# A change to a kernel

A Trainium2 kernel in Tile. Each change is traced through the code before it is run; then its result is given, and at the end why.

## The reference

~~~python
import numpy as np
import jax
import jax.numpy as jnp
def _softmax(x, axis=-1):
    return jax.nn.softmax(x, axis=axis)
def _gelu(x):
    return jax.nn.gelu(x, approximate=True)
def _silu(x):
    return jax.nn.silu(x)
def _sigmoid(x):
    return jax.nn.sigmoid(x)
def _layernorm(x, axis=-1, eps=1e-05):
    m = jnp.mean(x, axis=axis, keepdims=True)
    v = jnp.var(x, axis=axis, keepdims=True)
    return (x - m) / jnp.sqrt(v + eps)
def _scatter_add(tgt, idx, src, axis=0):
    return tgt.at[idx].add(src)
def _segment_sum(src, seg, n):
    return jax.ops.segment_sum(src, seg, n)
kernel_name = 'mk_macaron_d1_jaxref_r4_16e6c2'
def setup_inputs(seed: int=0):
    np.random.seed(seed)
    _w = jnp.asarray
    def _L0_attn_setup():
        import jax, jax.numpy as jnp
        import numpy as np
        B, T, C = (4, 1024, 256)
        H = 16
        LS = 64
        EPS = 1e-06
        def rmsnorm(x, w):
            xf = x.astype(jnp.float32)
            y = xf * jax.lax.rsqrt(jnp.mean(xf * xf, axis=-1, keepdims=True) + EPS)
            return y.astype(x.dtype) * w
        key = jax.random.key(seed)
        k1, k2, k3 = jax.random.split(key, 3)
        x = jax.random.normal(k1, (B, T, C), dtype=jnp.float32)
        w_qkv = jax.random.normal(k2, (C, 3 * C), dtype=jnp.float32) * (1.0 / np.sqrt(C))
        ln_w = jnp.ones((C,), dtype=jnp.float32)
        w_proj = jax.random.normal(k3, (C, C), dtype=jnp.float32) * (1.0 / np.sqrt(C))
        return {'x': x, 'w_qkv': w_qkv, 'ln_w': ln_w, 'w_proj': w_proj}
    _L0_attn_in = _L0_attn_setup()
    def _L0_ffn_setup():
        import jax, jax.numpy as jnp
        import numpy as np
        B, S, H = (4, 512, 256)
        E, K = (8, 2)
        I_R, I_S = (4 * H, 8 * H)
        CAP_FACTOR = 1.25
        SCALE = 1.0
        key = jax.random.key(seed)
        ks = jax.random.split(key, 9)
        std = 0.02
        return {'x': jax.random.normal(ks[0], (B, S, H), jnp.float32), 'router_w': std * jax.random.normal(ks[1], (E, H), jnp.float32), 'rg': std * jax.random.normal(ks[2], (E, H, I_R), jnp.float32), 'ru': std * jax.random.normal(ks[3], (E, H, I_R), jnp.float32), 'rd': std * jax.random.normal(ks[4], (E, I_R, H), jnp.float32), 'sg': std * jax.random.normal(ks[5], (H, I_S), jnp.float32), 'su': std * jax.random.normal(ks[6], (H, I_S), jnp.float32), 'sd': std * jax.random.normal(ks[7], (I_S, H), jnp.float32)}
    _L0_ffn_in = _L0_ffn_setup()
    _d = {'L0_attn_x': _L0_attn_in['x'], 'L0_attn_w_qkv': _L0_attn_in['w_qkv'], 'L0_attn_ln_w': _L0_attn_in['ln_w'], 'L0_attn_w_proj': _L0_attn_in['w_proj'], 'L0_ffn_router_w': _L0_ffn_in['router_w'], 'L0_ffn_rg': _L0_ffn_in['rg'], 'L0_ffn_ru': _L0_ffn_in['ru'], 'L0_ffn_rd': _L0_ffn_in['rd'], 'L0_ffn_sg': _L0_ffn_in['sg'], 'L0_ffn_su': _L0_ffn_in['su'], 'L0_ffn_sd': _L0_ffn_in['sd']}
    _x0 = _d['L0_attn_x']
    _d['L0_attn_x'] = jax.random.normal(jax.random.fold_in(jax.random.key(seed), 1), (2, 2048, 256), dtype=_x0.dtype)
    del _x0
    return _d
def reference(L0_attn_x, L0_attn_w_qkv, L0_attn_ln_w, L0_attn_w_proj, L0_ffn_router_w, L0_ffn_rg, L0_ffn_ru, L0_ffn_rd, L0_ffn_sg, L0_ffn_su, L0_ffn_sd):
    def _L0_attn_ref(x, w_qkv, ln_w, w_proj):
        import jax, jax.numpy as jnp
        import numpy as np
        B, T, C = (4, 1024, 256)
        H = 16
        LS = 64
        EPS = 1e-06
        def rmsnorm(x, w):
            xf = x.astype(jnp.float32)
            y = xf * jax.lax.rsqrt(jnp.mean(xf * xf, axis=-1, keepdims=True) + EPS)
            return y.astype(x.dtype) * w
        Bx, Tx, Cx = x.shape
        ng = Tx // LS
        hd = Cx // H
        xg = x.reshape(Bx, ng, LS, Cx)
        qkv = jnp.einsum('bglc,cd->bgld', xg, w_qkv)
        q, k, v = jnp.split(qkv, 3, axis=-1)
        q = rmsnorm(q, ln_w)
        k = rmsnorm(k, ln_w)
        q = q.reshape(Bx, ng, LS, H, hd).transpose(0, 1, 3, 2, 4)
        k = k.reshape(Bx, ng, LS, H, hd).transpose(0, 1, 3, 2, 4)
        v = v.reshape(Bx, ng, LS, H, hd).transpose(0, 1, 3, 2, 4)
        scale = 1.0 / np.sqrt(hd)
        att = jnp.einsum('bghqd,bghkd->bghqk', q, k) * scale
        causal = jnp.tril(jnp.ones((LS, LS), dtype=bool))
        att = jnp.where(causal, att, -jnp.finfo(att.dtype).max)
        att = jax.nn.softmax(att, axis=-1)
        y = jnp.einsum('bghqk,bghkd->bghqd', att, v)
        y = y.transpose(0, 1, 3, 2, 4).reshape(Bx, Tx, Cx)
        return jnp.einsum('btc,cd->btd', y, w_proj)
    def _L0_ffn_ref(x, router_w, rg, ru, rd, sg, su, sd):
        import jax, jax.numpy as jnp
        import numpy as np
        B, S, H = (4, 512, 256)
        E, K = (8, 2)
        I_R, I_S = (4 * H, 8 * H)
        CAP_FACTOR = 1.25
        SCALE = 1.0
        b, s, h = x.shape
        T = b * s
        capacity = max(int(CAP_FACTOR * T / E), 1)
        xf = x.reshape(T, h)
        eps = jnp.finfo(x.dtype).eps
        xn = xf * jax.lax.rsqrt(jnp.mean(xf * xf, axis=-1, keepdims=True) + eps)
        logits = xn @ router_w.T
        probs = jax.nn.softmax(logits, axis=-1)
        topk_p, topk_i = jax.lax.top_k(probs, K)
        rw = topk_p / jnp.sum(topk_p, axis=-1, keepdims=True)
        one_hot = jax.nn.one_hot(topk_i, E, dtype=x.dtype)
        mask = one_hot.sum(1)
        wdense = (one_hot * rw[..., None]).sum(1)
        sel = mask.T.astype(bool)
        order = jnp.argsort(~sel, axis=1, stable=True)
        dispatch = order[:, :capacity]
        count = sel.sum(axis=1)
        valid = (jnp.arange(capacity)[None, :] < count[:, None]).astype(x.dtype)
        xg = xf[dispatch]
        gate = jax.nn.silu(jnp.einsum('ech,ehi->eci', xg, rg))
        up = jnp.einsum('ech,ehi->eci', xg, ru)
        eout = jnp.einsum('eci,eih->ech', gate * up, rd)
        w = jnp.take_along_axis(wdense.T, dispatch, axis=1)
        contrib = eout * (w * valid)[..., None]
        routed = jnp.zeros_like(xf).at[dispatch.reshape(-1)].add(contrib.reshape(-1, h))
        shared = jax.nn.silu(x @ sg) * (x @ su) @ sd
        return shared + SCALE * routed.reshape(b, s, h)
    x = L0_attn_x
    x = x + 0.5 * _L0_ffn_ref(_layernorm(x, axis=-1), L0_ffn_router_w, L0_ffn_rg, L0_ffn_ru, L0_ffn_rd, L0_ffn_sg, L0_ffn_su, L0_ffn_sd)
    x = x + _L0_attn_ref(_layernorm(x, axis=-1), L0_attn_w_qkv, L0_attn_ln_w, L0_attn_w_proj)
    x = x + 0.5 * _L0_ffn_ref(_layernorm(x, axis=-1), L0_ffn_router_w, L0_ffn_rg, L0_ffn_ru, L0_ffn_rd, L0_ffn_sg, L0_ffn_su, L0_ffn_sd)
    return x
_drawn_inputs = setup_inputs
def setup_inputs(seed=0):
    import zlib
    import numpy as np
    out = dict(_drawn_inputs(seed))
    spreads = {'L0_attn_ln_w': (1.0, 0.2)}
    factors = {'L0_ffn_router_w': 3.758, 'L0_ffn_rg': 3.293, 'L0_ffn_ru': 3.254, 'L0_ffn_rd': 3.248}
    for name, (base, spread) in spreads.items():
        noise = np.random.default_rng([zlib.crc32(name.encode()), seed]).standard_normal(out[name].shape)
        drawn = base * np.exp(spread * noise) if base else spread * noise
        out[name] = jnp.asarray(drawn.astype(out[name].dtype))
    for name, factor in factors.items():
        out[name] = (out[name] * factor).astype(out[name].dtype)
    return out
~~~

## The kernel

This version passes the check below.

~~~python
from contextlib import ExitStack
import concourse.bass as bass
import concourse.tile as tile
from concourse import mybir
from concourse._compat import with_exitstack
from concourse.masks import make_identity
F32 = mybir.dt.float32
F32R = mybir.dt.float32r
F16 = mybir.dt.float16
BF16 = mybir.dt.bfloat16
I32 = mybir.dt.int32
U32 = mybir.dt.uint32
AF = mybir.ActivationFunctionType
ALU = mybir.AluOpType
AX = mybir.AxisListType
PSUM = bass.MemoryType.PSUM
DRAM = bass.MemoryType.DRAM
P = 128
H = 256
T = 4096
NB = 8
BT = 512
E = 8
CAP = 640
IR = 1024
IS = 2048
LN_EPS = 1e-5
RMS_EPS = 1.1920929e-07
SUBS = ((0, 384), (384, 256))
TERMS = ((0, 0), (0, 1), (1, 0))
class Net:
    def __init__(self, ctx, tc, ins):
        self.ctx = ctx
        self.tc = tc
        self.nc = tc.nc
        self.ins = ins
        nc = self.nc
        pool = lambda name, bufs, **k: ctx.enter_context(tc.tile_pool(name=name, bufs=bufs, **k))
        self.cst = pool("cst", 1)
        self.wsh = pool("wsh", 1)
        self.tok = pool("tok", 2)
        self.sm = pool("sm", 2)
        self.dr = pool("dr", 1, space=DRAM)
        self.ps_gu = pool("ps_gu", 3, space=PSUM)
        c = self.cst
        self.ident = c.tile([P, P], F32, name="ident")
        make_identity(nc, self.ident)
        self.tri = c.tile([P, P], BF16, name="tri")
        nc.gpsimd.memset(self.tri, 1.0)
        nc.gpsimd.affine_select(
            out=self.tri, in_=self.tri, pattern=[[1, P]], compare_op=ALU.is_gt,
            fill=0.0, base=0, channel_multiplier=-1)
        self.ones = c.tile([P, P], BF16, name="ones")
        nc.gpsimd.memset(self.ones, 1.0)
        self.iota8 = c.tile([P, E], F32, name="iota8")
        for e in range(E):
            nc.gpsimd.memset(self.iota8[:, e:e + 1], float(e))
        self.mhalf = c.tile([P, 8], F32, name="mhalf")
        nc.gpsimd.memset(self.mhalf, -0.5)
    def phase(self, name, ntok, nout):
        ctx = ExitStack()
        tc = self.tc
        pool = lambda n, bufs, **k: ctx.enter_context(
            tc.tile_pool(name=f"{name}_{n}", bufs=bufs, reuse_waits="tile", **k))
        self.ntok = ntok
        self.xt = pool("xt", 2)
        self.hp = pool("hp", 2)
        self.raw = pool("raw", 2)
        self.at = pool("at", 1)
        self.ps_out = pool("po", nout, space=PSUM)
        self.ps_m = pool("pm", 5 - nout, space=PSUM)
        return ctx
    def split(self, hi, lo, src, eng="act"):
        nc = self.nc
        if eng == "act":
            nc.scalar.copy(hi, src)
        elif eng == "pool":
            nc.gpsimd.tensor_copy(hi, src)
        else:
            nc.vector.tensor_copy(hi, src)
        nc.vector.tensor_tensor(out=lo, in0=src, in1=hi.bitcast(F32), op=ALU.subtract)
    def load_router(self, router_w):
        nc = self.nc
        r = self.raw.tile([E, H], F32, name="rtr", tag="raw")
        nc.sync.dma_start(out=r, in_=router_w)
        self.rwt = self.cst.tile([P, 2, 2, E], F32R, name="rwt")
        p = self.ps_m.tile([P, 2, E], F32, name="prt", tag="m")
        for k in range(2):
            nc.tensor.transpose(p[:, k, :], r[:, k * P:(k + 1) * P], self.ident[:E, :E])
        self.split(self.rwt[:, 0], self.rwt[:, 1], p)
    def load_shared(self, sg, su, sd):
        nc = self.nc
        w = self.wsh
        self.sgu = w.tile([P, 16, 2, 2, 2, P], F32R, name="sgu")
        self.sdw = w.tile([P, 16, 2, H], F32R, name="sdw")
        for c in range(0, 16, 2):
            r = self.raw.tile([P, 2, 2, 2 * P], F32, name=f"rs{c}", tag="raw")
            for i, s in enumerate((sg, su)):
                nc.sync.dma_start(
                    out=r[:, i], in_=s[:, c * P:(c + 2) * P].rearrange("(k p) f -> p k f", p=P))
            for j in range(2):
                src = r[:, :, :, j * P:(j + 1) * P]
                self.split(self.sgu[:, c + j, 0], self.sgu[:, c + j, 1], src)
            r2 = self.raw.tile([P, 2, H], F32, name=f"rd{c}", tag="raw2")
            nc.sync.dma_start(out=r2, in_=sd[c * P:(c + 2) * P].rearrange("(k p) f -> p k f", p=P))
            self.split(self.sdw[:, c:c + 2, 0], self.sdw[:, c:c + 2, 1], r2)
    def layernorm(self, x, X):
        nc = self.nc
        st = self.sm.tile([P, 4, 6], F32, name="st", tag="st")
        mv = self.sm.tile([P, 4, 2], F32, name="mv", tag="mv")
        rstd = self.sm.tile([P, 4], F32, name="rstd", tag="rstd")
        for t in range(4):
            nc.vector.bn_stats(out=st[:, t, :], in_=x[:, t, :])
        for t in range(4):
            nc.vector.bn_aggr(out=mv[:, t, :], in_=st[:, t, :])
        ve = self.sm.tile([P, 4], F32, name="ve", tag="ve")
        nc.vector.tensor_scalar_add(ve, mv[:, :, 1], LN_EPS)
        nc.gpsimd.tensor_tensor(out=rstd, in0=ve, in1=self.mhalf[:, :4], op=ALU.pow)
        for t in range(4):
            nc.vector.tensor_scalar(
                out=X[:, t, :], in0=x[:, t, :], scalar1=mv[:, t, 0:1], scalar2=rstd[:, t:t + 1],
                op0=ALU.subtract, op1=ALU.mult)
        return mv, rstd
    def transpose_split(self, X, hi, lo, nt, off=0):
        nc = self.nc
        for k in range(2):
            p = self.ps_m.tile([P, nt * P], F32, name="ptx", tag="m")
            for t in range(nt):
                nc.tensor.transpose(p[:, t * P:(t + 1) * P], X[:, off + t, k * P:(k + 1) * P], self.ident)
            sl = slice(off * P, (off + nt) * P)
            self.split(hi[:, k, sl], lo[:, k, sl], p)
    def front(self, x):
        X = self.tok.tile([P, 4, H], F32, name="X", tag="X")
        mv, rstd = self.layernorm(x, X)
        hi = self.xt.tile([P, 2, self.ntok], F32R, name="xhi", tag="xhi")
        lo = self.xt.tile([P, 2, self.ntok], F32R, name="xlo", tag="xlo")
        self.transpose_split(X, hi, lo, 4)
        return X, mv, rstd, hi, lo
    def route_init(self, n):
        nc = self.nc
        c = self.cst
        R = {}
        R["gidx"] = c.tile([P, 32, 2], I32, name=f"gidx{n}")
        R["valid"] = c.tile([P, 32, 2], F32, name=f"valid{n}")
        R["dl"] = c.tile([P, 32], F32, name=f"dl{n}")
        R["w"] = c.tile([P, 32, 2], F32, name=f"wt{n}")
        R["run"] = c.tile([P, E], BF16, name=f"run{n}")
        nc.gpsimd.memset(R["run"], 0.0)
        R["xg"] = self.dr.tile([E * CAP, H], F32, name=f"xg{n}")
        R["eo"] = self.dr.tile([E * CAP, H], F32, name=f"eo{n}")
        R["acc"] = self.dr.tile([T, H], F32, name=f"acc{n}")
        return R
    def route(self, R, b, X, mv, rstd, hi, lo):
        nc = self.nc
        sm = self.sm
        js = slice(b * 4, b * 4 + 4)
        pl = self.ps_m.tile([P, 4, E], F32, name="pl", tag="m")
        for t in range(4):
            n = 0
            for k in range(2):
                for (a, w) in TERMS:
                    nc.tensor.matmul(
                        pl[:, t, :], lhsT=(hi, lo)[a][:, k, t * P:(t + 1) * P], rhs=self.rwt[:, w, k, :],
                        start=(n == 0), stop=(n == 5))
                    n += 1
        rs = sm.tile([P, 4], F32, name="rs", tag="rs")
        nc.vector.tensor_tensor(out=rs, in0=rstd, in1=rstd, op=ALU.mult)
        nc.vector.tensor_tensor(out=rs, in0=rs, in1=mv[:, :, 1], op=ALU.mult)
        nc.vector.tensor_scalar_add(rs, rs, RMS_EPS)
        nc.gpsimd.tensor_tensor(out=rs, in0=rs, in1=self.mhalf[:, :4], op=ALU.pow)
        L = sm.tile([P, 4, E], F32, name="L", tag="L")
        nc.vector.tensor_tensor(out=L, in0=pl, in1=rs.unsqueeze(2).to_broadcast([P, 4, E]), op=ALU.mult)
        mx = sm.tile([P, 4, E], F32, name="mx", tag="mx")
        ix = sm.tile([P, 4, E], U32, name="ix", tag="ix")
        for t in range(4):
            nc.vector.max(out=mx[:, t, :], in_=L[:, t, :])
            nc.vector.max_index(out=ix[:, t, :], in_max=mx[:, t, :], in_values=L[:, t, :])
        nc.vector.tensor_tensor(out=R["dl"][:, js], in0=mx[:, :, 1], in1=mx[:, :, 0], op=ALU.subtract)
        ef = sm.tile([P, 4, 2], F32, name="ef", tag="ef")
        nc.vector.tensor_copy(ef, ix[:, :, 0:2])
        oh = sm.tile([P, 4, 2, E], F32, name="oh", tag="oh")
        nc.vector.tensor_tensor(
            out=oh, in0=ef.unsqueeze(3).to_broadcast([P, 4, 2, E]),
            in1=self.iota8.unsqueeze(1).unsqueeze(1).to_broadcast([P, 4, 2, E]), op=ALU.is_equal)
        M = sm.tile([P, 4, E], BF16, name="M", tag="M")
        nc.vector.tensor_tensor(out=M, in0=oh[:, :, 0, :], in1=oh[:, :, 1, :], op=ALU.add)
        C = sm.tile([P, 4, E], BF16, name="C", tag="C")
        nc.vector.tensor_copy(C[:, 0, :], R["run"])
        for t in range(3):
            nc.vector.tensor_tensor(out=C[:, t + 1, :], in0=C[:, t, :], in1=M[:, t, :], op=ALU.add)
        nc.vector.tensor_tensor(out=R["run"], in0=C[:, 3, :], in1=M[:, 3, :], op=ALU.add)
        pp = self.ps_m.tile([P, 4, E], F32, name="pp", tag="m")
        nc.tensor.matmul(pp, lhsT=self.tri, rhs=M, start=True, stop=False)
        nc.tensor.matmul(pp, lhsT=self.ones, rhs=C, start=False, stop=True)
        pk = sm.tile([P, 4, 2, E], F32, name="pk", tag="pk")
        nc.vector.tensor_tensor(
            out=pk, in0=oh, in1=pp.unsqueeze(2).to_broadcast([P, 4, 2, E]), op=ALU.mult)
        pos = sm.tile([P, 4, 2], F32, name="pos", tag="pos")
        nc.vector.tensor_reduce(out=pos, in_=pk, axis=AX.X, op=ALU.add)
        va = R["valid"][:, js, :]
        nc.vector.tensor_scalar(out=va, in0=pos, scalar1=float(CAP), scalar2=None, op0=ALU.is_lt)
        nc.vector.tensor_scalar_min(pos, pos, float(CAP - 1))
        gf = sm.tile([P, 4, 2], F32, name="gf", tag="gf")
        nc.vector.scalar_tensor_tensor(
            out=gf, in0=ef, scalar=float(CAP), in1=pos, op0=ALU.mult, op1=ALU.add)
        nc.vector.tensor_copy(R["gidx"][:, js, :], gf)
        df = sm.tile([P, 4, 2], F32, name="df", tag="df")
        nc.vector.tensor_scalar(out=df, in0=va, scalar1=-8192.0, scalar2=8192.0, op0=ALU.mult, op1=ALU.add)
        nc.vector.tensor_tensor(out=df, in0=df, in1=gf, op=ALU.add)
        di = sm.tile([P, 4, 2], I32, name="di", tag="di")
        nc.vector.tensor_copy(di, df)
        for t in range(4):
            for k in range(2):
                nc.gpsimd.indirect_dma_start(
                    out=R["xg"][:, :],
                    out_offset=bass.IndirectOffsetOnAxis(ap=di[:, t, k:k + 1], axis=0),
                    in_=X[:, t, :], in_offset=None, bounds_check=E * CAP - 1, oob_is_err=False)
    def route_weights(self, R):
        nc = self.nc
        w = R["w"]
        e = self.sm.tile([P, 32], F32, name="we", tag="we")
        s = self.sm.tile([P, 32], F32, name="ws", tag="ws")
        nc.scalar.activation(e, R["dl"], AF.Exp)
        nc.vector.tensor_scalar_add(s, e, 1.0)
        nc.vector.reciprocal(s, s)
        nc.vector.tensor_scalar_mul(s, s, 0.5)
        nc.vector.tensor_copy(w[:, :, 0], s)
        nc.vector.tensor_tensor(out=w[:, :, 1], in0=s, in1=e, op=ALU.mult)
        nc.vector.tensor_tensor(out=w, in0=w, in1=R["valid"], op=ALU.mult)
    def gate_up(self, wc, hi, lo, t0, n, h):
        nc = self.nc
        ps = []
        for i in range(2):
            p = self.ps_gu.tile([P, n], F32, name="pgu", tag="gu")
            j = 0
            for k in range(2):
                for (w, a) in TERMS:
                    nc.tensor.matmul(
                        p, lhsT=wc[:, w, i, k, :], rhs=(hi, lo)[a][:, k, t0:t0 + n],
                        start=(j == 0), stop=(j == 5))
                    j += 1
            ps.append(p)
        s = self.hp.tile([P, BT], F32, name="sl", tag="sl")
        nc.scalar.activation(s[:, :n], ps[0], AF.Silu)
        nc.vector.tensor_tensor(out=s[:, :n], in0=s[:, :n], in1=ps[1], op=ALU.mult)
        self.split(h[0][:, t0:t0 + n], h[1][:, t0:t0 + n], s[:, :n])
    def down(self, outs, nt, h, wd, c, nch):
        nc = self.nc
        for t in range(nt):
            o = outs[t // 2][:, (t % 2) * H:(t % 2 + 1) * H]
            for j, (a, w) in enumerate(TERMS):
                nc.tensor.matmul(
                    o, lhsT=h[a][:, t * P:(t + 1) * P], rhs=wd[:, w, :],
                    start=(c == 0 and j == 0 and t % 2 == 0), stop=(c == nch - 1 and j == 2),
                    skip_group_check=True)
    def hbuf(self):
        hh = self.hp.tile([P, self.ntok], F32R, name="hh", tag="hh")
        hl = self.hp.tile([P, self.ntok], F32R, name="hl", tag="hl")
        return hh, hl
    def shared(self, R, b, x, hi, lo):
        nc = self.nc
        outs = [self.ps_out.tile([P, BT], F32, name="po", tag="po") for _ in range(2)]
        for c in range(16):
            h = self.hbuf()
            self.gate_up(self.sgu[:, c], hi, lo, 0, BT, h)
            self.down(outs, 4, h, self.sdw[:, c], c, 16)
        for i in range(2):
            nc.vector.scalar_tensor_tensor(
                out=x[:, 2 * i:2 * i + 2, :], in0=outs[i].rearrange("p (t f) -> p t f", f=H), scalar=0.5,
                in1=x[:, 2 * i:2 * i + 2, :], op0=ALU.mult, op1=ALU.add)
        nc.sync.dma_start(
            out=R["acc"][b * BT:(b + 1) * BT].rearrange("(t p) f -> p t f", p=P), in_=x)
    def experts(self, R, rg, ru, rd):
        nc = self.nc
        for e in range(E):
            xe = self.raw.tile([P, 5, H], F32, name="xe", tag="xe")
            nc.sync.dma_start(out=xe, in_=R["xg"][e * CAP:(e + 1) * CAP].rearrange("(t p) f -> p t f", p=P))
            hi = self.xt.tile([P, 2, self.ntok], F32R, name="xhi", tag="xhi")
            lo = self.xt.tile([P, 2, self.ntok], F32R, name="xlo", tag="xlo")
            for t0, n in SUBS:
                self.transpose_split(xe, hi, lo, n // P, t0 // P)
            outs = [self.ps_out.tile([P, BT], F32, name="po", tag="po") for _ in range(3)]
            for c in range(8):
                r = self.raw.tile([P, 2, 2, P], F32, name="re", tag="raw")
                for i, s in enumerate((rg, ru)):
                    nc.sync.dma_start(
                        out=r[:, i], in_=s[e, :, c * P:(c + 1) * P].rearrange("(k p) f -> p k f", p=P))
                r2 = self.raw.tile([P, H], F32, name="re2", tag="raw2")
                nc.sync.dma_start(out=r2, in_=rd[e, c * P:(c + 1) * P])
                wc = self.raw.tile([P, 2, 2, 2, P], F32R, name="wc", tag="wc")
                self.split(wc[:, 0], wc[:, 1], r)
                wd = self.raw.tile([P, 2, H], F32R, name="wd", tag="wd")
                self.split(wd[:, 0], wd[:, 1], r2)
                h = self.hbuf()
                for t0, n in SUBS:
                    self.gate_up(wc, hi, lo, t0, n, h)
                self.down(outs, 5, h, wd, c, 8)
            eo = self.raw.tile([P, 5, H], F32, name="eo", tag="xe")
            for i in range(3):
                n = 2 if i < 2 else 1
                nc.vector.tensor_copy(
                    eo[:, 2 * i:2 * i + n, :], outs[i].rearrange("p (t f) -> p t f", f=H)[:, :n, :])
            nc.sync.dma_start(out=R["eo"][e * CAP:(e + 1) * CAP].rearrange("(t p) f -> p t f", p=P), in_=eo)
    def combine(self, R, b):
        nc = self.nc
        y = self.tok.tile([P, 4, H], F32, name="y", tag="x", bufs=3)
        nc.sync.dma_start(out=y, in_=R["acc"][b * BT:(b + 1) * BT].rearrange("(t p) f -> p t f", p=P))
        for t in range(4):
            j = b * 4 + t
            for k in range(2):
                g = self.tok.tile([P, H], F32, name="gk", tag="gk", bufs=2)
                nc.gpsimd.indirect_dma_start(
                    out=g, out_offset=None, in_=R["eo"][:, :],
                    in_offset=bass.IndirectOffsetOnAxis(ap=R["gidx"][:, j, k:k + 1], axis=0))
                nc.vector.scalar_tensor_tensor(
                    out=y[:, t, :], in0=g, scalar=R["w"][:, j, k:k + 1], in1=y[:, t, :],
                    op0=ALU.mult, op1=ALU.add)
        return y
    def attn_init(self, w_qkv, ln_w, w_proj):
        nc = self.nc
        a = self.at
        self.wqkv = a.tile([P, 2, 2, 3 * H], F32R, name="wqkv")
        self.wpr = a.tile([P, 2, 2, H], F32R, name="wpr")
        for k in range(2):
            for c0, n in ((0, 2 * H), (2 * H, H)):
                r = a.tile([P, 2 * H], F32, name="rq", tag="q32")[:, :n]
                nc.sync.dma_start(out=r, in_=w_qkv[k * P:(k + 1) * P, c0:c0 + n])
                self.split(self.wqkv[:, 0, k, c0:c0 + n], self.wqkv[:, 1, k, c0:c0 + n], r)
        wp = w_proj.rearrange("(j r c) f -> r j c f", r=2, c=16)
        for k in range(2):
            r = a.tile([P, H], F32, name="rp", tag="yy")
            for j in range(8):
                nc.sync.dma_start(out=r[j * 16:(j + 1) * 16], in_=wp[k, j])
            self.split(self.wpr[:, 0, k], self.wpr[:, 1, k], r)
        self.lnw = a.tile([P, 2, H], F32, name="lnw")
        nc.sync.dma_start(out=self.lnw[:, 1, :], in_=ln_w.unsqueeze(0).to_broadcast([P, H]))
        nc.vector.tensor_scalar_mul(self.lnw[:, 0, :], self.lnw[:, 1, :], 0.25)
        self.id16 = a.tile([P, P], F16, name="id16")
        nc.vector.tensor_copy(self.id16, self.ident)
        self.mask = a.tile([P, 64], F32, name="mask")
        m2 = a.tile([P, 64], F32, name="m2")
        for m, base in ((self.mask, 0), (m2, -64)):
            nc.gpsimd.memset(m, 0.0)
            nc.gpsimd.affine_select(
                out=m, in_=m, pattern=[[-1, 64]], compare_op=ALU.is_ge, fill=-3.0e38,
                base=base, channel_multiplier=1)
        nc.vector.tensor_copy(self.mask[64:P], m2[64:P])
        self.QT = []
        self.V2 = []
        for i in range(1):
            q = a.tile([P, 8, 2, 2, 64], F16, name=f"QT{i}")
            nc.gpsimd.memset(q, 0.0)
            self.QT.append(q)
        for i in range(2):
            v = a.tile([P, 2, 2, 8, 34], F16, name=f"V2{i}")
            nc.gpsimd.memset(v[:, :, 0, :, 32:33], 1.0)
            nc.gpsimd.memset(v[:, :, 1, :, 32:33], 0.0)
            self.V2.append(v)
        self.ati = 0
    def attn_qkv(self, X, t):
        nc = self.nc
        a = self.at
        QT = self.QT[0]
        V2 = self.V2[self.ati % 2]
        self.ati += 1
        hi = a.tile([P, 2, P], F32R, name="axh")
        lo = a.tile([P, 2, P], F32R, name="axl")
        p = self.ps_m.tile([P, 2, P], F32, name="pta", tag="m")
        for k in range(2):
            nc.tensor.transpose(p[:, k, :], X[:, t, k * P:(k + 1) * P], self.ident)
        self.split(hi, lo, p)
        pqk = self.ps_m.tile([P, 2, H], F32, name="pqk", tag="m")
        pv = self.ps_m.tile([P, H], F32, name="pv", tag="m")
        for ps, c0, n in ((pqk.rearrange("p a b -> p (a b)"), 0, 2 * H), (pv, 2 * H, H)):
            i = 0
            for k in range(2):
                for (x, w) in TERMS:
                    nc.tensor.matmul(
                        ps, lhsT=(hi, lo)[x][:, k, :], rhs=self.wqkv[:, w, k, c0:c0 + n],
                        start=(i == 0), stop=(i == 5))
                    i += 1
        ss = self.sm.tile([P, 2], F32, name="ss")
        qk = a.tile([P, 2, H], F32, name="qk", tag="q32")
        for i in range(2):
            nc.scalar.activation(qk[:, i, :], pqk[:, i, :], AF.Square, accum_out=ss[:, i:i + 1])
        nc.vector.tensor_scalar(
            out=ss, in0=ss, scalar1=1.0 / H, scalar2=1e-6, op0=ALU.mult, op1=ALU.add)
        nc.gpsimd.tensor_tensor(out=ss, in0=ss, in1=self.mhalf[:, :2], op=ALU.pow)
        qp = []
        for i in range(2):
            nc.vector.scalar_tensor_tensor(
                out=qk[:, i, :], in0=pqk[:, i, :], scalar=ss[:, i:i + 1], in1=self.lnw[:, i, :],
                op0=ALU.mult, op1=ALU.mult)
            s = a.tile([P, 16, 4, 16], F16, name=f"qs{i}")
            src = qk[:, i, :].rearrange("p (h c) -> p h c", c=16).unsqueeze(2).to_broadcast([P, 16, 2, 16])
            hsel, lsel = (s[:, :, 0:2, :], s[:, :, 2:4, :]) if i == 0 else (s[:, :, 0::2, :], s[:, :, 1::2, :])
            nc.scalar.copy(hsel, src)
            nc.vector.tensor_tensor(out=lsel, in0=src, in1=hsel, op=ALU.subtract)
            qp.append(s.rearrange("p (j r) a c -> p j (r a c)", r=2))
        KT = a.tile([P, 8, P], F16, name="KT")
        for i in range(2):
            p = self.ps_m.tile([P, 8, P], F16, name="pT", tag="m")
            for j in range(8):
                nc.tensor.transpose(p[:, j, :], qp[i][:, j, :], self.id16)
            if i == 0:
                for r in range(2):
                    (nc.scalar.copy if r == 0 else nc.vector.tensor_copy)(
                        QT[r * 64:(r + 1) * 64, :, :, r, :],
                        p[r * 64:(r + 1) * 64].rearrange("p j (g q) -> p j g q", q=64))
            else:
                nc.vector.tensor_copy(KT, p)
        vs = a.tile([P, 2, H], F16, name="vs")
        nc.scalar.copy(vs[:, 0, :], pv)
        nc.vector.tensor_tensor(out=vs[:, 1, :], in0=pv, in1=vs[:, 0, :], op=ALU.subtract)
        for g in range(2):
            for d in range(2):
                nc.vector.tensor_copy(
                    V2[d * 64:(d + 1) * 64, g, :, :, 0:32],
                    vs[g * 64:(g + 1) * 64].rearrange("p l (j c) -> p l j c", c=32))
        return QT, KT, V2
    def attn_scores(self, QT, KT, S):
        nc = self.nc
        for g in range(2):
            p = self.ps_m.tile([P, 8, 64], F32, name="psc", tag="m")
            for j in range(8):
                nc.tensor.matmul(
                    p[:, j, :], lhsT=QT[:, j, g].rearrange("p r q -> p (r q)"),
                    rhs=KT[:, j, g * 64:(g + 1) * 64], start=True, stop=True)
            nc.vector.tensor_tensor(
                out=S[:, g * 8:(g + 1) * 8, :], in0=p,
                in1=self.mask.unsqueeze(1).to_broadcast([P, 8, 64]), op=ALU.add)
        mx = self.sm.tile([P, 16], F32, name="amx")
        nc.vector.tensor_reduce(out=mx, in_=S, axis=AX.X, op=ALU.max)
        nc.gpsimd.tensor_tensor(
            out=S, in0=S, in1=mx.unsqueeze(2).to_broadcast([P, 16, 64]), op=ALU.subtract)
    def attn_out(self, S, V2, y, t):
        nc = self.nc
        a = self.at
        e16 = a.tile([P, 16, 2, 64], F16, name="e16")
        nc.scalar.copy(e16[:, :, 0, :], S)
        nc.vector.tensor_tensor(out=e16[:, :, 1, :], in0=S, in1=e16[:, :, 0, :], op=ALU.subtract)
        Y = a.tile([P, 2, 8, 16], F32, name="Y", tag="yy")
        for g in range(2):
            p = self.ps_m.tile([P, 8, P], F16, name="pE", tag="m")
            for j in range(8):
                nc.tensor.transpose(
                    p[:, j, :], e16[:, g * 8 + j].rearrange("p l k -> p (l k)"), self.id16)
            ET = a.tile([P, 8, P], F16, name="ET")
            (nc.vector.tensor_copy if g == 0 else nc.scalar.copy)(ET, p)
            py = self.ps_m.tile([P, 8, 33], F32, name="py", tag="m")
            for j in range(8):
                for l in range(2):
                    nc.tensor.matmul(
                        py[:, j, :], lhsT=ET[:, j, :], rhs=V2[:, g, l, j, 0:33], start=(l == 0), stop=(l == 1))
            rc = self.sm.tile([P, 8], F32, name="rc")
            nc.vector.reciprocal(rc, py[:, :, 32])
            for r in range(2):
                sl = slice(r * 64, (r + 1) * 64)
                nc.vector.tensor_tensor(
                    out=Y[sl, g], in0=py[sl, :, r * 16:(r + 1) * 16],
                    in1=rc[sl].unsqueeze(2).to_broadcast([64, 8, 16]), op=ALU.mult)
        p = self.ps_m.tile([P, 2, 2, 64], F32, name="pyt", tag="m")
        for g in range(2):
            nc.tensor.transpose(
                p[:, g].rearrange("p r q -> p (r q)"), Y[:, g].rearrange("p j c -> p (j c)"), self.ident)
        yt = [a.tile([P, 2, 2, 64], F32R, name=f"yt{i}") for i in range(2)]
        self.split(yt[0], yt[1], p.rearrange("p g r q -> p r g q"))
        po = self.ps_m.tile([P, H], F32, name="pao", tag="m")
        i = 0
        for r in range(2):
            for (x, w) in TERMS:
                nc.tensor.matmul(
                    po, lhsT=yt[x][:, r].rearrange("p g q -> p (g q)"), rhs=self.wpr[:, w, r, :],
                    start=(i == 0), stop=(i == 5))
                i += 1
        nc.vector.tensor_tensor(out=y[:, t, :], in0=po, in1=y[:, t, :], op=ALU.add)
    def attention(self, y):
        nc = self.nc
        X = self.tok.tile([P, 4, H], F32, name="X", tag="X")
        self.layernorm(y, X)
        for t in range(0, 4, 2):
            S = self.at.tile([P, 2, 16, 64], F32, name="S")
            vs = []
            for u in range(2):
                QT, KT, V2 = self.attn_qkv(X, t + u)
                self.attn_scores(QT, KT, S[:, u])
                vs.append(V2)
            nc.scalar.activation(S, S, AF.Exp)
            for u in range(2):
                self.attn_out(S[:, u], vs[u], y, t + u)
def view(d, b):
    return d[b * BT:(b + 1) * BT].rearrange("(t p) f -> p t f", p=P)
@with_exitstack
def macaron(ctx, tc, x, w_qkv, ln_w, w_proj, router_w, rg, ru, rd, sg, su, sd, out):
    nc = tc.nc
    x = x.rearrange("b s h -> (b s) h")
    out = out.rearrange("b s h -> (b s) h")
    n = Net(ctx, tc, None)
    n.nqt = 2
    R1 = n.route_init(0)
    R2 = n.route_init(1)
    x2 = n.dr.tile([T, H], F32, name="x2")
    def load(src, b):
        xb = n.tok.tile([P, 4, H], F32, name="x", tag="x", bufs=3)
        nc.sync.dma_start(out=xb, in_=view(src, b))
        return xb
    def shared(R, src, b):
        xb = load(src, b)
        X, mv, rstd, hi, lo = n.front(xb)
        n.shared(R, b, xb, hi, lo)
    def route(R, src, b, xb=None):
        if xb is None:
            xb = load(src, b)
        X, mv, rstd, hi, lo = n.front(xb)
        n.route(R, b, X, mv, rstd, hi, lo)
        return xb, hi, lo
    with n.phase("a", BT, 2):
        zt = n.raw.tile([P, H], F32, name="zero")
        nc.gpsimd.memset(zt, 0.0)
        for R in (R1, R2):
            for e in range(2):
                nc.sync.dma_start(
                    out=R["xg"][e * 4 * CAP:(e + 1) * 4 * CAP].rearrange("(t p) f -> p t f", p=P),
                    in_=zt.unsqueeze(1).to_broadcast([P, 20, H]))
        n.load_router(router_w)
        n.load_shared(sg, su, sd)
        for b in range(6):
            if b < 5:
                xb, hi, lo = route(R1, x, b)
                n.shared(R1, b, xb, hi, lo)
            else:
                shared(R1, x, b)
            if b == 4:
                for b2 in (5, 6, 7):
                    route(R1, x, b2)
        n.route_weights(R1)
    with n.phase("b", CAP, 3):
        n.experts(R1, rg, ru, rd)
    with n.phase("c", BT, 2):
        n.attn_init(w_qkv, ln_w, w_proj)
        def att(b):
            y = n.combine(R1, b)
            n.attention(y)
            nc.sync.dma_start(out=view(x2, b), in_=y)
            route(R2, x2, b, y)
        order = [("a", 0), ("a", 1), ("s1", 6), ("a", 2), ("s1", 7), ("a", 3), ("s2", 0), ("a", 4), ("s2", 1),
                 ("a", 5), ("s2", 2), ("a", 6), ("s2", 3), ("a", 7), ("s2", 4)]
        for k, b in order:
            if k == "a":
                att(b)
            elif k == "s1":
                shared(R1, x, b)
            else:
                shared(R2, x2, b)
        n.route_weights(R2)
    with n.phase("d", CAP, 3):
        n.experts(R2, rg, ru, rd)
    with n.phase("e", BT, 2):
        for b in range(5, 8):
            shared(R2, x2, b)
        for b in range(NB):
            y = n.combine(R2, b)
            nc.sync.dma_start(out=view(out, b), in_=y)
_INS = ['L0_attn_x', 'L0_attn_w_qkv', 'L0_attn_ln_w', 'L0_attn_w_proj', 'L0_ffn_router_w', 'L0_ffn_rg',
        'L0_ffn_ru', 'L0_ffn_rd', 'L0_ffn_sg', 'L0_ffn_su', 'L0_ffn_sd']
_OUTS = [((2, 2048, 256), 'float32')]
def kernel(**inputs):
    import numpy as _np
    import concourse.bacc as _bacc
    import concourse.tile as _tile
    from concourse import mybir as _mybir
    from concourse.bass_utils import run_bass_kernel_spmd as _run
    nc = _bacc.Bacc("TRN2", target_bir_lowering=False, num_devices=1)
    arrays, args = {}, []
    for name in _INS:
        a = _np.ascontiguousarray(inputs[name])
        arrays[f"in_{name}_dram"] = a
        args.append(nc.dram_tensor(f"in_{name}_dram", a.shape, _mybir.dt.from_np(a.dtype), kind="ExternalInput").ap())
    for i, (shape, dtype) in enumerate(_OUTS):
        dt = _mybir.dt.from_np(_np.dtype(dtype))
        args.append(nc.dram_tensor(f"out_{i}_dram", shape, dt, kind="ExternalOutput").ap())
    with _tile.TileContext(nc) as tc:
        macaron(tc, *args)
    r = _run(nc, [arrays], core_ids=[0])
    got = tuple(r.results[0][f"out_{i}_dram"] for i in range(len(_OUTS)))
    return got[0]
~~~

## The check

Each version is built for the chip and then run in the instruction-level simulator with its race detector on. The run must end, and the outputs must be finite and agree with the reference within bounds. A version can fail by a data race, a semaphore race, a deadlock, NaN or inf, wrong values, a read of memory that it has not written, or a refusal by the build. The simulator fills memory that was never written with NaN and refuses most reads of bytes that still belong to an earlier tile. Tile gives a tile its slot at its first write; tiles of one tag take their slots in the order in which the code first writes them, while other ready work may be reordered; a deadlock over slots is found when the kernel is built.

## Change 1, to the kernel above

~~~diff
--- before.py
+++ after.py
@@ -69,6 +69,8 @@
         self.at = pool("at", 1)
         self.ps_out = pool("po", nout, space=PSUM)
         self.ps_m = pool("pm", 5 - nout, space=PSUM)
+        self.pend = None
+        ctx.callback(lambda: self.defer(None))
         return ctx
     def split(self, hi, lo, src, eng="act"):
         nc = self.nc
@@ -253,6 +255,10 @@
                     o, lhsT=h[a][:, t * P:(t + 1) * P], rhs=wd[:, w, :],
                     start=(c == 0 and j == 0 and t % 2 == 0), stop=(c == nch - 1 and j == 2),
                     skip_group_check=True)
+    def defer(self, f):
+        p, self.pend = self.pend, f
+        if p is not None:
+            p()
     def hbuf(self):
         hh = self.hp.tile([P, self.ntok], F32R, name="hh", tag="hh")
         hl = self.hp.tile([P, self.ntok], F32R, name="hl", tag="hl")
@@ -263,13 +269,17 @@
         for c in range(16):
             h = self.hbuf()
             self.gate_up(self.sgu[:, c], hi, lo, 0, BT, h)
-            self.down(outs, 4, h, self.sdw[:, c], c, 16)
-        for i in range(2):
-            nc.vector.scalar_tensor_tensor(
-                out=x[:, 2 * i:2 * i + 2, :], in0=outs[i].rearrange("p (t f) -> p t f", f=H), scalar=0.5,
-                in1=x[:, 2 * i:2 * i + 2, :], op0=ALU.mult, op1=ALU.add)
-        nc.sync.dma_start(
-            out=R["acc"][b * BT:(b + 1) * BT].rearrange("(t p) f -> p t f", p=P), in_=x)
+            def fin(c=c, h=h):
+                self.down(outs, 4, h, self.sdw[:, c], c, 16)
+                if c < 15:
+                    return
+                for i in range(2):
+                    nc.vector.scalar_tensor_tensor(
+                        out=x[:, 2 * i:2 * i + 2, :], in0=outs[i].rearrange("p (t f) -> p t f", f=H), scalar=0.5,
+                        in1=x[:, 2 * i:2 * i + 2, :], op0=ALU.mult, op1=ALU.add)
+                nc.sync.dma_start(
+                    out=R["acc"][b * BT:(b + 1) * BT].rearrange("(t p) f -> p t f", p=P), in_=x)
+            self.defer(fin)
     def experts(self, R, rg, ru, rd):
         nc = self.nc
         for e in range(E):
@@ -294,13 +304,18 @@
                 h = self.hbuf()
                 for t0, n in SUBS:
                     self.gate_up(wc, hi, lo, t0, n, h)
-                self.down(outs, 5, h, wd, c, 8)
-            eo = self.raw.tile([P, 5, H], F32, name="eo", tag="xe")
-            for i in range(3):
-                n = 2 if i < 2 else 1
-                nc.vector.tensor_copy(
-                    eo[:, 2 * i:2 * i + n, :], outs[i].rearrange("p (t f) -> p t f", f=H)[:, :n, :])
-            nc.sync.dma_start(out=R["eo"][e * CAP:(e + 1) * CAP].rearrange("(t p) f -> p t f", p=P), in_=eo)
+                def fin(e=e, c=c, h=h, wd=wd, outs=outs):
+                    self.down(outs, 5, h, wd, c, 8)
+                    if c < 7:
+                        return
+                    eo = self.raw.tile([P, 5, H], F32, name="eo", tag="xe")
+                    for i in range(3):
+                        n = 2 if i < 2 else 1
+                        nc.vector.tensor_copy(
+                            eo[:, 2 * i:2 * i + n, :], outs[i].rearrange("p (t f) -> p t f", f=H)[:, :n, :])
+                    nc.sync.dma_start(
+                        out=R["eo"][e * CAP:(e + 1) * CAP].rearrange("(t p) f -> p t f", p=P), in_=eo)
+                self.defer(fin)
     def combine(self, R, b):
         nc = self.nc
         y = self.tok.tile([P, 4, H], F32, name="y", tag="x", bufs=3)
~~~

### Trace

1. The diff by hunk.
 - `phase`: sets `self.pend = None` and registers `ctx.callback(lambda: self.defer(None))` after the pools are entered.
 - `defer`: stores one closure and runs the one stored before it.
 - `shared`: `down`, the final add into `x` and the store to `R["acc"]` move into `fin`. This touches tags `hh`, `hl`, `po`, `x` and the DRAM rows of `acc`.
 - `experts`: `down`, the `eo` copies and the store to `R["eo"]` move into `fin`. This touches tags `hh`, `hl`, `wd`, `po`, `xe` and the DRAM rows of `eo`.

2. Closure binding. In `shared`, `c` and `h` are defaults, while `outs`, `x`, `b` and `R` are locals of that call and never rebound in it. In `experts`, `e`, `c`, `h`, `wd` and `outs` are all defaults and `R` is constant. No late binding picks up a wrong value.

3. Do two `hh`/`hl` slots suffice in `shared`?
 - Trip c=0: h0 written, fin0 stored.
 - Trip c=1: h1 written, then `defer` runs fin0, which reads h0.
 - Trip c=2: h2 needs h0's slot, and h0's last reader, down(0), has already been issued.
 - Trip c=15: h15 is written and fin14 runs; fin15 stays pending.
 At most two are live, matching `hp` with 2 buffers. `sl` is consumed inside `gate_up`.

4. Do the `po` banks overlap between blocks? New `outs` tiles are created at the start of the next `shared`, but their first write is down(c=0), issued by the `defer` at c=1. The old block's fin15 is issued by the `defer` at c=0, so its reads of the old `outs` come first. With `nout` 2, and 3 in `experts`, the old tiles are released before the new ones are written. The accumulation order within each bank is unchanged: `start` on c=0, j=0, even t, then the odd half without it.

5. Expert tags. `wd` for c is read after `wd` for c+1 is written, and `wd` for c+2 is written after down(c): two slots, two buffers. `xe` now has first writes in the order xe0, xe1, eo0, xe2, eo1. At eo0, xe0 has been fully transposed; at xe2, xe1 has been; at eo1, eo0 needs only its DMA. Nothing waits on a later first write of its own tag.

6. Tag `x`, 3 slots. In phase a, x4 stays held by its pending fin15 while routes 5, 6 and 7 load. Each routed tile is finished with by its own layernorm, so two slots circulate, and fin15 creates no tile whose slot could depend on them. In phase c, while x6 of "s1" is pending, y2 and x7 use the other two slots, and fin15 of block 6 is issued in the c=0 trip of block 7. The count is exactly three.

7. Does the exit callback run with its pools open? An exit stack unwinds last in, first out; the callback is entered after `xt`, `hp`, `raw`, `at`, `po` and `pm`, so it runs first. In phase b the pending fin for e=7, c=7 allocates `eo` from a live `raw` and stores the last 640 rows of `R["eo"]` before phase c gathers them. Phase a's pending block 5 is stored at its exit likewise.

8. A moved store must still precede its reader. The reader is `combine`: `nc.sync.dma_start(out=y, in_=R["acc"][b * BT:(b + 1) * BT]...)`.
 - Phase c, R1 block 6: fin15 is issued during ("s1", 7), while ("a", 6) comes after ("s2", 2). Closed.
 - R1 block 7: fin15 is issued during ("s2", 0), while ("a", 7) comes after ("s2", 3). Closed.
 - R2 blocks 0 to 3 drain at the next "s2"; block 4 drains at the exit of phase c. Their readers are in phase e. Closed.

9. Phase e. `for b in range(5, 8): shared(R2, x2, b)` runs first.
 - Block 5: its fin15 is issued in block 6's c=0 trip.
 - Block 6: its fin15 is issued in block 7's c=0 trip.
 - Block 7: the c=15 `defer` runs fin14 and leaves fin15 pending. No later `shared` follows.
 Then `for b in range(NB): y = n.combine(R2, b)` runs for 0 to 7, and `combine` never calls `defer`. The pending fin15 is issued only by the callback when the `with` block exits, after combine(R2, 7).

10. Does any other line write rows 3584 to 4095 of R2's `acc`? `route_init` only makes the tile `acc1`. The zero fill in phase a covers `R["xg"]` only. R1's `acc` is a different tile, `acc0`. The sole writer of those rows is the store in block 7's fin15. Thus combine(R2, 7) is traced before that writer, and the tracked dependence becomes write-after-read: the store waits for the load, and the load waits for nothing that fills the rows. The load reads 512 rows of 256 floats that have never been written, and they go through the add into y and out to `view(out, 7)`.

11. Could this become a slot deadlock? x7 of phase e stays held until fin15's store, which must follow y7's load. The tiles y0 to y7 share tag `x` with it. Slots come from those that are free, so two remain to circulate, and y2 can take y0's slot after its output DMA. A strict rotation would send y2 to x7's slot and close a cycle, but the slots are described as a free pool.

12. Forecast. The hand-off within and between blocks is sound; the fault is the last deferred block of phase e. Its `acc` rows are read before their only writer on every schedule, since the order is fixed as the code is traced. The load of never-written DRAM comes first; the NaN that the simulator places there follows from it into block 7 of the output, and that is the second way the same fault could be reported. A deadlock over tag `x` is a lesser possibility.

Verdict before the run: it reads memory that it has not written, or goes out of bounds (chance of passing: 3 in 100).

### Result

The version produced NaN or inf.

~~~text
NonfiniteError: acc1_110 has 131072 nan elements, 100%
~~~

## Trying a fix

Step 9 already found this fault. The message's `acc1_110` is the tile of step 10, and its 131072 nan elements are 512 rows of 256 floats; 100% means the whole view is unwritten. The repair must issue block 7's pending `fin` before the first `combine` of phase e.

~~~diff
--- before.py
+++ after.py
@@ -574,4 +574,5 @@
         for b in range(5, 8):
             shared(R2, x2, b)
+        n.defer(None)
         for b in range(NB):
             y = n.combine(R2, b)
~~~

The last down, add and store of block 7 are now traced before `combine(R2, 7)`, so its load waits for the store that fills the rows. The exit callback then finds nothing pending. No tile is added, and x7's last access is now traced before y0's first write. Phases a to d are as they were; what remains is a value error or race that the NaN stopped the run from showing. Chance of passing: 95 in 100.

The patched version passed the check.

The run confirms the cause: one flush ahead of the combine loop makes the outputs finite and within bounds. The patched version was not run on a chip. It cures the fault and keeps every deferral between chunks and blocks. The try's "must issue block 7's pending `fin` before the first `combine`" is too strong: only `combine(R2, 7)` loads those rows, so a flush just before it also orders store and load.

## Why change 1 failed

The rule that decides the case is in the check's statement: memory that was never written holds NaN. A dependence tracked in traced order can make the load wait only for a store traced before it. Before the change, `shared` issued its own store to `R["acc"]` before it returned, which protected these rows. On a chip the order traced is the same, so block 7 would be combined from stale DRAM bytes: harm, not run.

The trace in hindsight. The cause was forecast correctly; the kind of report was not. Steps 9 and 10 decided it.

Step 12 is off in its ranking: "The load of never-written DRAM comes first" as a fault of its own, with NaN only "the second way". The checker reported NaN in the tile, and the message names no refusal of a read.

The result settles step 11's doubt: the build gave a program and the run got as far as the load, so no slot deadlock stopped the build. The patched version has none either.

To carry over. When work is deferred by one step through a pending closure, list each place where the chain ends and check that the last closure is flushed before the first reader of what it stores, not merely before the pools close.
